# A change to a kernel

A Trainium2 kernel in raw Bass. Each change is traced through the code before it is run; then its result is given, and at the end why.

## The inputs

From the reference program:

~~~python
kernel_name = 'mk_seq_preln_d1_jaxref_r8_e61fa3'
~~~

The reference program's inputs, by name, type and shape:

~~~text
L0_attn_chunk: float32 [16, 512, 128]
L0_attn_Wq: float32 [128, 128]
L0_attn_bq: float32 [128]
L0_attn_Wk: float32 [128, 128]
L0_attn_bk: float32 [128]
L0_attn_Wv: float32 [128, 128]
L0_attn_bv: float32 [128]
L0_attn_Wo: float32 [128, 128]
L0_attn_bo: float32 [128]
L0_ffn_gate_w: float32 [8, 128]
L0_ffn_gate_b: float32 [8]
L0_ffn_w1: float32 [8, 256, 128]
L0_ffn_b1: float32 [8, 256]
L0_ffn_w3: float32 [8, 256, 128]
L0_ffn_b3: float32 [8, 256]
L0_ffn_w2: float32 [8, 128, 128]
L0_ffn_b2: float32 [8, 128]
L0_ffn_sw1: float32 [256, 128]
L0_ffn_sb1: float32 [256]
L0_ffn_sw3: float32 [256, 128]
L0_ffn_sb3: float32 [256]
L0_ffn_sw2: float32 [128, 128]
L0_ffn_sb2: float32 [128]
~~~

## The kernel

This version passes the check below. Parts that the changes do not touch are left out, as marked.

~~~python
from contextlib import ExitStack
import concourse.bass as bass
from concourse import mybir
F32 = mybir.dt.float32
F32R = mybir.dt.float32r
BF16 = mybir.dt.bfloat16
U32 = mybir.dt.uint32
I32 = mybir.dt.int32
ACT = mybir.ActivationFunctionType
ALU = mybir.AluOpType
AX_X = mybir.AxisListType.X
P = 128
D = 128
TOK = 512
CH = TOK // P
NR = 8
NE = NR + 1
TOP_K = 2
LIMIT = 7.0
LN_EPS = 1e-5
DEN_EPS = 1e-6
LO = 32
C_BUP, C_BQ, C_BK, C_BV, C_SB2, N_COL = 0, 4 * NE, 4 * NE + 1, 4 * NE + 2, 4 * NE + 3, 4 * NE + 4
ROW = D + 2
W_DOWN, W_B2, W_BIAS, W_ALL = 4 * P, 4 * P + D, 4 * P + 2 * D, 4 * P + 2 * D + 4
OFF = [(0, 1), (0, 2), (0, 3), (2, 3), (1, 2), (1, 3)]
Q = TOK // CH
HELD = 6
FULL = 12
MIXED = 7
ONE_BANK = 8
EARLY = 9
NO = 9
NW = 5
def block_kernel(nc, x_in, w_up, w_down, attn_w, cols, rows, gate_w, b2rows, out):
    T = x_in.shape[0]
    NB = T // TOK
    REGION = T + Q
    NF = (TOP_K * T - NR * (TOK - 1) + TOK - 1) // TOK
    LEFT = TOP_K * T - NF * TOK
    NGR = ((LEFT + NR * (Q - 1)) // Q + CH - 1) // CH
    NQ = NGR * CH
    NS = NQ - LEFT // Q
    NG = NR + 1
    ROWS = NR * REGION + NS * Q
    DUMP = TOP_K * T
    x_b = x_in.rearrange("(b c p) d -> b p c d", c=CH, p=P)
    out_b = out.rearrange("(b c p) d -> b p c d", c=CH, p=P)
    disp = nc.dram_tensor("disp", [ROWS, ROW], F32, kind="Internal").ap()
    res = nc.dram_tensor("res", [DUMP + (NR + NS) * Q, D], F32, kind="Internal").ap()
    pad = nc.dram_tensor("pad", [NR * Q, ROW], F32, kind="Internal").ap()
    wpack = nc.dram_tensor("wpack", [P, NE, W_ALL], F32, kind="Internal").ap()
# ... lines 53 to 61 left out
    R = len(order)
    place_of = {unit: r for r, unit in enumerate(order)}
    FIRST_GROUP = place_of["g", 0]
    NU = len(units)
    with ExitStack() as ctx:
        def sb(name, shape, dt=F32):
            return ctx.enter_context(nc.sbuf_tensor(name, shape, dt))
        def sem(name):
            return ctx.enter_context(nc.semaphore(name))
# ... lines 71 to 78 left out
        gate_sb = sb("gate_sb", [P, NR])
        shared_w = sb("shared_w", [P, W_DOWN + D])
        ident, causal, ones = sb("ident", [P, P]), sb("causal", [P, P]), sb("ones", [P, P])
        before_bf, ones_bf = sb("before_bf", [P, P], BF16), sb("ones_bf", [P, P], BF16)
        before_f = sb("before_f", [P, P])
        expert_id = sb("expert_id", [P, NR])
        acc = sb("acc", [P, NB * CH, D])
        ynT = sb("ynT", [P, T])
        slot = sb("slot", [P, NB, TOP_K, CH], U32)
        stats, mv = sb("stats", [P, 2, CH, 6]), sb("mv", [P, 2, CH, 2])
        ve, log_ve, seed = sb("ve", [P, 2, CH]), sb("log_ve", [P, 2, CH]), sb("seed", [P, 2, CH])
        newton, newton2 = sb("newton", [P, 2, CH]), sb("newton2", [P, 2, CH])
        rstd, shift = sb("rstd", [P, 2, CH]), sb("shift", [P, 2, CH])
        arena = sb("arena", [P, 8 * TOK])
        xn = arena[:, 0:TOK].rearrange("p (c d) -> p c d", d=D)
        xnT, q_exp, q_relu, qf, k_exp, k_relu, kf = [arena[:, i * TOK:(i + 1) * TOK] for i in range(1, 8)]
        back_low = [arena[:, 2 * i * TOK:2 * (i + 1) * TOK].rearrange("p (c k d) -> p c k d", k=TOP_K, d=D) for i in range(4)]
        v1 = [sb(f"v1_{i}", [P, CH, D + 1]) for i in range(2)]
        a_all = sb("a_all", [P, 10, P])
        a_diag, a_off = a_all[:, 0:CH], a_all[:, CH:]
        rden = sb("rden", [P, CH])
        ynb_all = sb("ynb_all", [P, 3, TOP_K, CH, ROW])
        ynb = [ynb_all[:, i] for i in range(3)]
        r_max, r_lg, r_ex = sb("r_max", [P, CH]), sb("r_lg", [P, CH, NR]), sb("r_ex", [P, CH, NR])
        r_sum, r_inv, r_sc = sb("r_sum", [P, CH]), sb("r_inv", [P, CH]), sb("r_sc", [P, CH, NR])
        r_b, r_top = sb("r_b", [P, CH, NR]), sb("r_top", [P, CH, 8])
        r_idx = sb("r_idx", [P, CH, 8], U32)
        onehot = sb("onehot", [P, TOP_K, CH, NR], BF16)
        chosen = sb("chosen", [P, CH + 1, NR], BF16)
        r_pos = sb("r_pos", [P, CH, NR])
        r_sel, r_selw = sb("r_sel", [P, TOP_K, CH, NR]), sb("r_selw", [P, TOP_K, CH, NR])
        base = [sb(f"base{i}", [P, NR]) for i in range(2)]
        region = [sb(f"region{i}", [1, NG]) for i in range(3)]
        upto = sb("upto", [1, NR])
        below = sb("below", [1, NR])
# ... lines 114 to 118 left out
        earlier = sb("earlier", [1, NG, NR])
        ahead = sb("ahead", [1, NG, NR])
        first = sb("first", [1, NG])
        start = sb("start", [1, NG])
        step = sb("step", [1, NG])
# ... lines 124 to 130 left out
        tab_row = sb("tab_row", [1, NF + NQ], I32)
        wt = [sb(f"wt{i}", [P, W_ALL]) for i in range(NW - 1)] + [a_all[:].rearrange("p k t -> p (k t)")[:, 0:W_ALL]]
        ynb_flat = ynb_all[:].rearrange("p b k c d -> p (b k c d)")
        wq = [space[:, 0:CH * W_ALL].rearrange("p (q w) -> p q w", w=W_ALL) for space in (arena, ynb_flat)]
        xg_all = sb("xg_all", [P, 8, CH, ROW])
        xg = [xg_all[:, i] for i in range(8)]
# ... lines 137 to 140 left out
        xT = [sb(f"xT{i}", [P, TOK]) for i in range(2)]
        h3 = [[sb(f"h3{i}{h}", [P, TOK]) for h in "gl"] for i in range(2)]
        gate_act = [sb(f"gate_act{i}", [P, TOK]) for i in range(2)]
        glu = [sb(f"glu{i}", [P, TOK]) for i in range(2)]
        lin = [sb(f"lin{i}", [P, TOK]) for i in range(2)]
        act = [sb(f"act{i}", [P, TOK]) for i in range(2)]
        o_sb = [sb(f"o_sb{i}", [P, CH, D]) for i in range(NO)]
        bank = [ctx.enter_context(nc.psum_tensor(f"bank{k}", [P, TOK], F32)) for k in range(8)]
        x_loaded = [sem(f"x_loaded{n}") for n in range(NB)]
        c_loaded, aw_loaded, g_loaded, sw_loaded = sem("c_loaded"), sem("aw_loaded"), sem("g_loaded"), sem("sw_loaded")
        w_packed = sem("w_packed")
        pool_const, dve_const, act_const, const_mm = sem("pool_const"), sem("dve_const"), sem("act_const"), sem("const_mm")
        norm_step, log_done, seed_done, newton_step, rstd_done, xn_ready, yn_ready = sem("norm_step"), sem("log_done"), sem("seed_done"), sem("newton_step"), sem("rstd_done"), sem("xn_ready"), sem("yn_ready")
        t1_mm, xnT_ready, k_mm, q_mm, v_mm = sem("t1_mm"), sem("xnT_ready"), sem("k_mm"), sem("q_mm"), sem("v_mm")
        k_act, q_act, qk_ready, v_ready = sem("k_act"), sem("q_act"), sem("qk_ready"), sem("v_ready")
        diag_mm, off_mm, off2_mm = sem("diag_mm"), sem("off_mm"), sem("off2_mm")
        diag_ready, off_ready, off2_ready = sem("diag_ready"), sem("off_ready"), sem("off2_ready")
        num_mm, rden_ready, y_ready = sem("num_mm"), sem("rden_ready"), sem("y_ready")
        t2_mm, ynT_ready, lg_mm, lg_ready, ex_ready = sem("t2_mm"), sem("ynT_ready"), sem("lg_mm"), sem("lg_ready"), sem("ex_ready")
        max_done, route_step, onehot_ready, chosen_ready, place_mm = sem("max_done"), sem("route_step"), sem("onehot_ready"), sem("chosen_ready"), sem("place_mm")
        place_step, slot_ready = sem("place_step"), sem("slot_ready")
        copied = [sem(f"copied{i}") for i in range(3)]
        id_done = sem("id_done")
        sent = [sem(f"sent{i}") for i in range(3)]
        tab_step, pad_tab, tile_tab, padded, spared, pad_zero, pad_ids, pad_kept = sem("tab_step"), sem("pad_tab"), sem("tile_tab"), sem("padded"), sem("spared"), sem("pad_zero"), sem("pad_ids"), sem("pad_kept")
        wq_in = [sem(f"wq_in{i}") for i in range(2)]
        wt_in = [sem(f"wt_in{i}") for i in range(NW)]
        xg_in = [sem(f"xg_in{i}") for i in range(8)]
        xT_mm, xT_ready = sem("xT_mm"), sem("xT_ready")
        up_mm, h3_copied, h_used = sem("up_mm"), sem("h3_copied"), sem("h_used")
        ga_ready, glu_ready, lin_ready, act_ready = sem("ga_ready"), sem("glu_ready"), sem("lin_ready"), sem("act_ready")
        down_mm, biased, rows_done = sem("down_mm"), sem("biased"), sem("rows_done")
        scattered = [sem(f"scattered{i}") for i in range(NO)]
        back_in = [sem(f"back_in{i}") for i in range(8)]
        left_ready = sem("left_ready")
        summed, first_added, stored = sem("summed"), sem("first_added"), sem("stored")
        early_out, late_out = sem("early_out"), sem("late_out")
        def x_chunks(n):
            return acc[:, CH * n:CH * (n + 1)]
        def unit_of(r):
            return units.index(order[r])
        def unit_of_tile(j):
            return units.index(("t", j))
        def unit_of_group(g):
            return units.index(("g", g))
        def unit_of_batch(n):
            return units.index(("s", n))
        def xT_bank(r):
            return bank[6 if r < ONE_BANK else 6 + r % 2]
        def xg_loaded(r):
            return sum(16 if order[i][0] == "t" else 16 * CH for i in range(r % 8, r + 1, 8))
        def yn_bank(n):
            return bank[3 if n < NB - 2 else 6]
        def sent_in(n):
            return 16 * TOP_K * CH * (n // 3 + 1)
        def scattered_in(j):
            return 16 * CH * (j // NO + 1)
        def norms_of(r):
            return slice(0 if r < NB else 1, 2 if r >= 3 else 1)
        def biases(u, k):
            kind, i = units[u]
            if kind == "s":
                return [(slice(0, TOK), col[:, k:k + 1])]
            if kind == "t":
                return [(slice(0, TOK), wt[i % NW][:, W_BIAS + k:W_BIAS + k + 1])]
            return [(slice(c * Q, (c + 1) * Q), wq[i % 2][:, c, W_BIAS + k:W_BIAS + k + 1]) for c in range(CH)]
        block = ctx.enter_context(nc.Block())
        @block.sync
        def _(sp):
# ... lines 210 to 226 left out
            def second_copy(n):
                sp.wait_ge(yn_ready, n + 1)
                b = n % 3
                sp.dma_start(ynb[b][:, 1, :, 0:D], ynb[b][:, 0, :, 0:D]).then_inc(copied[b], 16)
            for n in range(NB - 2):
                second_copy(n)
                if n == 3:
                    sp.wait_ge(pad_ids, 1)
                    sp.dma_start(pad.rearrange("(s p) d -> p s d", p=P), pad_src[:, 0:NR]).then_inc(pad_kept, 16)
                    sp.dma_start(disp[NR * REGION:].rearrange("(s p) d -> p s d", p=P), pad_src[:, NR:]).then_inc(spared, 16)
            def expert_in(dst, i):
                r = sp.value_load(tab_e[0:1, i:i + 1], min_val=1, max_val=NR)
                return sp.dma_start(dst, wpack[:, bass.ds(r, 1)].rearrange("p e w -> p (e w)"))
# ... lines 240 to 254 left out
            def tokens_in(r):
                kind, i = order[r]
                if r >= 8:
                    sp.wait_ge(rows_done, unit_of(r - 8) + 1)
                if kind == "t":
                    at = sp.value_load(tab_row[0:1, i:i + 1], min_val=0, max_val=NR * REGION - TOK)
                    sp.dma_start(xg[r % 8], disp[bass.ds(at, TOK)].rearrange("(p c) d -> p c d", c=CH)).then_inc(xg_in[r % 8], 16)
                else:
                    for c in range(CH):
                        e = NF + CH * i + c
                        at = sp.value_load(tab_row[0:1, e:e + 1], min_val=0, max_val=ROWS - Q)
                        sp.dma_start(xg[r % 8][:, c], disp[bass.ds(at, Q)]).then_inc(xg_in[r % 8], 16)
# ... lines 267 to 296 left out
            def wait_out(n):
                if n < EARLY:
                    sp.wait_ge(early_out, n + 1)
                else:
                    sp.wait_ge(late_out, n - EARLY + 1)
            def results_in(n):
                if n >= 8:
                    wait_out(n - 8)
                sp.dma_start(back[n % 8][:], res_b[n]).then_inc(back_in[n % 8], 16)
# ... lines 306 to 316 left out
        def _(act_e):
            act_e.preload_act_table_set("natural_log_exp_and_others")
            def seed_of(r):
                has = norms_of(r)
                act_e.wait_ge(norm_step, 3 * r + 3)
                act_e.activation(log_ve[:, has], ve[:, has], ACT.Ln).then_inc(log_done, 1)
                act_e.wait_ge(log_done, r + 1)
                if r > 0:
                    act_e.wait_ge(rstd_done, r)
                act_e.activation(seed[:, has], log_ve[:, has], ACT.Exp, scale=-0.5).then_inc(seed_done, 1)
            seed_of(0)
            act_e.wait_ge(const_mm, 1)
            act_e.activation(wov[:], bank[1][:, 0:D], ACT.Copy).then_inc(act_const, 1)
            act_e.activation(bias_row[:], bank[1][0:LO + 1, D:3 * D].rearrange("p (k d) -> p k d", d=D), ACT.Copy).then_inc(act_const, 1)
            act_e.wait_ge(dve_const, 2)
            act_e.activation(bias_hl[:], bias_row[:], ACT.Copy)
            act_e.activation(eps_hl[:], eps_row[:], ACT.Copy).then_inc(act_const, 1)
            act_e.wait_ge(pool_const, 4)
            act_e.activation(pair[:], pair_f[:], ACT.Copy).then_inc(act_const, 1)
            def norm1(n):
                act_e.wait_ge(rstd_done, n + 1)
                if n > 0:
                    act_e.wait_ge(t1_mm, n)
                for c in range(CH):
                    i = act_e.activation(xn[:, c], acc[:, CH * n + c], ACT.Identity, bias=shift[:, 0, c:c + 1],
                                         scale=rstd[:, 0, c:c + 1])
                i.then_inc(xn_ready, 1)
            def to_xnT(n):
                act_e.wait_ge(t1_mm, n + 1)
                if n > 0:
                    act_e.wait_ge(v_mm, n)
                act_e.activation(xnT, bank[6][:], ACT.Copy).then_inc(xnT_ready, 1)
            def feature(n):
                act_e.wait_ge(k_mm, n + 1)
                if n > 0:
                    act_e.wait_ge(qk_ready, 2 * n)
                act_e.activation(k_exp, bank[1][:], ACT.Exp, bias=col[:, C_BK:C_BK + 1])
                act_e.activation(k_relu, bank[1][:], ACT.Relu, bias=col[:, C_BK:C_BK + 1]).then_inc(k_act, 1)
                act_e.wait_ge(q_mm, n + 1)
                act_e.activation(q_exp, bank[2][:], ACT.Exp, bias=col[:, C_BQ:C_BQ + 1])
                act_e.activation(q_relu, bank[2][:], ACT.Relu, bias=col[:, C_BQ:C_BQ + 1]).then_inc(q_act, 1)
            def to_v1(n):
                act_e.wait_ge(v_mm, n + 1)
                if n > 1:
                    act_e.wait_ge(num_mm, 2 * (n - 1))
                act_e.activation(v1[n % 2][:, :, 0:D], bank[3][:].rearrange("p (c d) -> p c d", d=D), ACT.Copy).then_inc(v_ready, 1)
            def to_a_off(n):
                act_e.wait_ge(off_mm, n + 1)
                if n > 0:
                    act_e.wait_ge(num_mm, 2 * n)
                act_e.activation(a_off[:, 0:4], bank[0][:].rearrange("p (k t) -> p k t", t=P), ACT.Copy).then_inc(off_ready, 1)
                act_e.wait_ge(off2_mm, n + 1)
                act_e.activation(a_off[:, 4:6], bank[2][:, 0:2 * P].rearrange("p (k t) -> p k t", t=P),
                                 ACT.Copy).then_inc(off2_ready, 1)
            def norm2(n):
                b = n % 3
                act_e.wait_ge(rstd_done, n + 4)
                if n >= 3:
                    act_e.wait_ge(sent[b], sent_in(n - 3))
                for c in range(CH):
                    i = act_e.activation(ynb[b][:, 0, c, 0:D], acc[:, CH * n + c], ACT.Identity, bias=shift[:, 1, c:c + 1],
                                         scale=rstd[:, 1, c:c + 1])
                i.then_inc(yn_ready, 1)
            def to_ynT(n):
                act_e.wait_ge(t2_mm, n + 1)
                act_e.activation(ynT[:, n * TOK:(n + 1) * TOK], yn_bank(n)[:], ACT.Copy).then_inc(ynT_ready, 1)
            def route_exp(n):
                act_e.wait_ge(lg_ready, n + 1)
                act_e.activation(r_ex[:], r_lg[:], ACT.Exp).then_inc(ex_ready, 1)
            def copy_h3(u, half):
                if u >= 2:
                    act_e.wait_ge(h_used, 2 * (u - 2) + half + 1)
                act_e.wait_ge(up_mm, 4 * u + 2 * half + 1)
                for part, bias in biases(u, 2 * half):
                    i = act_e.activation(h3[u % 2][half][:, part], bank[2 * half][:, part], ACT.Identity, bias=bias)
                i.then_inc(h3_copied, 1)
            def to_xT(u):
                r = place_of[units[u]]
                act_e.wait_ge(xT_mm, r + 1)
                if u >= 2:
                    act_e.wait_ge(up_mm, 4 * (u - 1))
                act_e.activation(xT[u % 2][:], xT_bank(r)[:], ACT.Copy).then_inc(xT_ready, 1)
            def gelu(u):
                act_e.wait_ge(ga_ready, u + 1)
                if u >= 2:
                    act_e.wait_ge(act_ready, u - 1)
                act_e.activation(glu[u % 2][:], gate_act[u % 2][:], ACT.Gelu_apprx_sigmoid).then_inc(glu_ready, 1)
            norm1(0)
            to_xnT(0)
            seed_of(1)
            for i in range(NB):
                feature(i)
                if i >= 2:
                    norm2(i - 2)
                to_v1(i)
                if i + 1 < NB:
                    norm1(i + 1)
                if i >= 2:
                    to_ynT(i - 2)
                if i + 1 < NB:
                    to_xnT(i + 1)
                seed_of(i + 2)
                to_a_off(i)
                if i >= 2:
                    route_exp(i - 2)
            norm2(NB - 2)
            to_ynT(NB - 2)
            route_exp(NB - 2)
            to_xT(0)
            seed_of(NB + 2)
            copy_h3(0, 0)
            norm2(NB - 1)
            copy_h3(0, 1)
            to_ynT(NB - 1)
            route_exp(NB - 1)
            gelu(0)
            to_xT(1)
            for u in range(1, NU):
                copy_h3(u, 0)
                if u + 1 < NU and units[u + 1][0] != "s":
                    to_xT(u + 1)
                copy_h3(u, 1)
                gelu(u)
        @block.vector
        def _(dve):
            def per_expert(small):
                return small.unsqueeze(2).to_broadcast([P, CH, NR])
            def norm_stats(r, part):
                first, second, has = r < NB, r >= 3, norms_of(r)
                if part == 0 and first:
                    dve.wait_ge(x_loaded[r], 16)
                    for c in range(CH):
# ... lines 449 to 451 left out
                if part == 1:
                    if second:
                        dve.wait_ge(y_ready, r - 2)
                        for c in range(CH):
# ... lines 456 to 462 left out
                    dve.wait_ge(norm_step, 3 * r + 2)
                    dve.tensor_scalar(ve[:, has], mv[:, has, :, 1], LN_EPS, None, ALU.add).then_inc(norm_step, 1)
            def rsqrt(r):
                has = norms_of(r)
                dve.wait_ge(seed_done, r + 1)
                dve.scalar_tensor_tensor(newton[:, has], ve[:, has], -0.5, seed[:, has], ALU.mult, ALU.mult).then_inc(newton_step, 1)
                dve.wait_ge(newton_step, 3 * r + 1)
                dve.tensor_tensor(newton2[:, has], newton[:, has], seed[:, has], ALU.mult).then_inc(newton_step, 1)
                if r > 0:
                    dve.wait_ge(xn_ready, min(r, NB))
                if r > 3:
                    dve.wait_ge(yn_ready, r - 3)
                dve.wait_ge(newton_step, 3 * r + 2)
                dve.scalar_tensor_tensor(rstd[:, has], newton2[:, has], 1.5, seed[:, has], ALU.add, ALU.mult).then_inc(newton_step, 1)
                dve.wait_ge(newton_step, 3 * r + 3)
                dve.scalar_tensor_tensor(shift[:, has], mv[:, has, :, 0], -1.0, rstd[:, has], ALU.mult, ALU.mult).then_inc(rstd_done, 1)
            def features(n):
                if n > 0:
                    dve.wait_ge(off2_mm, n)
                dve.wait_ge(k_act, n + 1)
                dve.scalar_tensor_tensor(kf, k_exp, 1.0, k_relu, ALU.min, ALU.add).then_inc(qk_ready, 1)
                dve.wait_ge(q_act, n + 1)
                dve.scalar_tensor_tensor(qf, q_exp, 1.0, q_relu, ALU.min, ALU.add).then_inc(qk_ready, 1)
            def diagonal(n):
                dve.wait_ge(diag_mm, n + 1)
                if n > 0:
                    dve.wait_ge(num_mm, 2 * n)
                dve.tensor_tensor(a_diag, bank[1][:].rearrange("p (c t) -> p c t", t=P),
                                  causal[:].unsqueeze(1).to_broadcast([P, CH, P]), ALU.mult).then_inc(diag_ready, 1)
            def residual(n):
                o = [bank[4 + g][:, 0:2 * (D + 1)].rearrange("p (c d) -> p c d", d=D + 1) for g in range(2)]
                for g in range(2):
                    dve.wait_ge(num_mm, 2 * n + g + 1)
                    i = dve.reciprocal(rden[:, 2 * g:2 * g + 2], o[g][:, :, D])
                i.then_inc(rden_ready, 1)
                dve.wait_ge(rden_ready, n + 1)
                for c in range(CH):
                    i = dve.scalar_tensor_tensor(acc[:, CH * n + c], o[c // 2][:, c % 2, 0:D], rden[:, c:c + 1],
                                                 acc[:, CH * n + c], ALU.mult, ALU.add)
                i.then_inc(y_ready, 1)
            def route_logits(n):
                dve.wait_ge(lg_mm, n + 1)
                lg = bank[7][:, 0:CH * NR].rearrange("p (c r) -> p c r", r=NR)
                dve.reduce_max(r_max[:], lg, AX_X).then_inc(max_done, 1)
                dve.wait_ge(max_done, n + 1)
                dve.tensor_tensor(r_lg[:], lg, per_expert(r_max[:]), ALU.subtract).then_inc(lg_ready, 1)
            def route_choice(n):
# ... lines 510 to 516 left out
                dve.tensor_tensor(r_b[:], r_sc[:], row[:, D:D + NR].unsqueeze(1).to_broadcast([P, CH, NR]),
                                  ALU.add).then_inc(route_step, 1)
                dve.wait_ge(route_step, 6 * n + 4)
                for c in range(CH):
# ... lines 521 to 531 left out
                if n > 0:
                    dve.wait_ge(place_mm, n)
                dve.tensor_tensor(chosen[:, 0:CH], onehot[:, 0], onehot[:, 1], ALU.add).then_inc(chosen_ready, 1)
            def route_place(n):
                dve.wait_ge(onehot_ready, n + 1)
# ... lines 537 to 543 left out
                dve.tensor_tensor(base[1 - n % 2][:], bank[7][:, 64 + CH * NR:64 + (CH + 1) * NR], base[n % 2][:],
                                  ALU.add).then_inc(place_step, 1)
                dve.wait_ge(place_step, 3 * n + 2)
                dve.tensor_tensor(r_sel[:], onehot[:], r_pos[:].unsqueeze(1).to_broadcast([P, TOP_K, CH, NR]),
# ... lines 548 to 554 left out
            def table(part, stages):
# ... lines 556 to 561 left out
                def across(small, shape):
                    return small.unsqueeze(2).to_broadcast(shape)
                if 0 in stages:
                    dve.wait_ge(place_step, 3 * (NB if part else NB - HELD))
                    if part:
                        dve.wait_ge(left_ready, part)
# ... lines 568 to 575 left out
                if 1 in stages:
# ... lines 577 to 579 left out
                    dve.wait_ge(tab_step, done + 4)
                    dve.reduce_sum(first[:], ahead[:], AX_X).then_inc(tab_step, 1)
                    dve.wait_ge(tab_step, done + 5)
                    dve.scalar_tensor_tensor(start[:], first[:], -float(size), region[part][:], ALU.mult, ALU.add)
                    dve.tensor_tensor(reached[:, 0:k], across(tile_no[:, 0:k], [1, k, NG]),
                                      first[:].unsqueeze(1).to_broadcast([1, k, NG]), ALU.is_ge).then_inc(tab_step, 1)
                if 2 in stages:
                    dve.wait_ge(tab_step, done + 6)
# ... lines 588 to 591 left out
                    dve.tensor_tensor(reached_step[:, 0:k], reached[:, 0:k], step[:].unsqueeze(1).to_broadcast([1, k, NG]), ALU.mult)
                    dve.tensor_scalar(tab_e[:, some], tile_e[:, 0:k], float(NR), None, ALU.min).then_inc(tab_step, 1)
                    dve.wait_ge(tab_step, done + 8)
                    dve.reduce_sum(tile_row[:, 0:k], reached_step[:, 0:k], AX_X).then_inc(tab_step, 1)
                    dve.wait_ge(tab_step, done + 9)
                    dve.scalar_tensor_tensor(tab_row[:, some], tile_no[:, 0:k], float(size), tile_row[:, 0:k], ALU.mult,
                                             ALU.add).then_inc(tile_tab, 1)
                if 3 in stages:
                    dve.tensor_tensor(upto[:], first[:, 0:NR], tiles[:], ALU.add)
                    dve.tensor_scalar(below[:], first[:, 0:NR], float(k), None, ALU.min).then_inc(tab_step, 1)
                    dve.wait_ge(tab_step, done + 10)
                    dve.scalar_tensor_tensor(taken[:], upto[:], float(k), below[:], ALU.min, ALU.subtract).then_inc(tab_step, 1)
                    dve.wait_ge(tab_step, done + 11)
                    dve.scalar_tensor_tensor(region[part + 1][:, 0:NR], taken[:], float(TOK), region[part][:, 0:NR], ALU.mult,
                                             ALU.add).then_inc(left_ready, 1)
            def gate(u):
                r = u % 2
                dve.wait_ge(h3_copied, 2 * u + 1)
                dve.wait_ge(up_mm, 4 * u + 2)
                if u >= 2:
                    dve.wait_ge(glu_ready, u - 1)
                for part, bias in biases(u, 1):
                    i = dve.scalar_tensor_tensor(gate_act[r][:, part], bank[1][:, part], bias, h3[r][0][:, part], ALU.add, ALU.mult)
                i.then_inc(h_used, 1)
                dve.wait_ge(h_used, 2 * u + 1)
                dve.tensor_scalar(gate_act[r][:], gate_act[r][:], LIMIT, None, ALU.min).then_inc(ga_ready, 1)
            def linear(u):
                r = u % 2
                dve.wait_ge(h3_copied, 2 * u + 2)
                dve.wait_ge(up_mm, 4 * u + 4)
                for part, bias in biases(u, 3):
                    i = dve.scalar_tensor_tensor(lin[r][:, part], bank[3][:, part], bias, h3[r][1][:, part], ALU.add, ALU.mult)
                i.then_inc(h_used, 1)
                dve.wait_ge(h_used, 2 * u + 2)
                dve.tensor_scalar(lin[r][:], lin[r][:], LIMIT, -LIMIT, ALU.min, ALU.max).then_inc(lin_ready, 1)
            def activate(u):
                r = u % 2
                dve.wait_ge(lin_ready, u + 1)
                dve.wait_ge(glu_ready, u + 1)
                if u >= 2:
                    dve.wait_ge(down_mm, u - 1)
                dve.scalar_tensor_tensor(act[r][:], lin[r][:], 1.0, glu[r][:], ALU.add, ALU.mult).then_inc(act_ready, 1)
            def take_rows(u):
                kind, i = units[u]
                dve.wait_ge(down_mm, u + 1)
                got = bank[4 + u % 2][:].rearrange("p (c d) -> p c d", d=D)
                if kind == "s":
                    dve.tensor_tensor(x_chunks(i), got, x_chunks(i), ALU.add).then_inc(rows_done, 1)
                else:
                    r = place_of[kind, i]
# ... lines 642 to 644 left out
                    dve.tensor_copy(ids_of[:, r % 16], xg[r % 8][:, :, D].bitcast(U32))
                    dve.tensor_tensor(o_sb[r % NO][:], got, b2, ALU.add).then_inc(biased, 1)
                    dve.wait_ge(biased, r + 1)
                    dve.tensor_tensor(o_sb[r % NO][:], o_sb[r % NO][:], xg[r % 8][:, :, D + 1:].to_broadcast([P, CH, D]),
                                      ALU.mult).then_inc(rows_done, 1)
            def add_choice(n, k):
                if k == 0:
                    dve.wait_ge(back_in[n % 8], 16 * (n // 8 + 1))
                    dve.wait_ge(rows_done, unit_of_batch(n) + 1)
                else:
                    dve.wait_ge(first_added, n - EARLY + 1)
                dve.tensor_tensor(x_chunks(n), x_chunks(n), back[n % 8][:, :, k], ALU.add).then_inc(late_out if k else first_added, 1)
            dve.wait_ge(c_loaded, 32)
            dve.tensor_copy(wide[:, 0], col[:, C_BV:C_BV + 1].to_broadcast([P, P]))
# ... lines 659 to 668 left out
            dve.wait_ge(act_const, 2)
            dve.tensor_tensor(bias_row[:, 0], bias_row[:, 0], row[0:LO + 1, 0:D], ALU.add).then_inc(dve_const, 1)
            dve.wait_ge(dve_const, 2)
            dve.wait_ge(act_const, 3)
# ... lines 673 to 732 left out
        def _(pool):
            pool.memset(ident[:], 0.0).then_inc(pool_const, 1)
            pool.memset(causal[:], 1.0).then_inc(pool_const, 1)
            pool.memset(ones[:], 1.0).then_inc(pool_const, 1)
# ... lines 737 to 740 left out
            def ids(n):
                b = n % 3
                if n >= 3:
                    pool.wait_ge(sent[b], sent_in(n - 3))
                pool.iota(ynb[b][:, :, :, D].bitcast(U32), pattern=[[1, TOP_K], [TOP_K, CH]], base=TOP_K * TOK * n,
                          channel_multiplier=TOP_K * CH).then_inc(id_done, 1)
            def send(n, g):
                b, k = n % 3, g // 2
                if g == 0:
                    pool.wait_ge(slot_ready, n + 1)
                    pool.wait_ge(id_done, n + 1)
                if g == 2:
                    pool.wait_ge(copied[b], 16 * (n // 3 + 1))
                for c in range(2 * (g % 2), 2 * (g % 2) + 2):
                    pool.indirect_dma_start(out=disp, out_offset=bass.IndirectOffsetOnAxis(ap=slot[:, n, k, c:c + 1], axis=0),
                                            in_=ynb[b][:, k, c], in_offset=None).then_inc(sent[b], 16)
            def scatter(j):
                pool.wait_ge(rows_done, unit_of(j) + 1)
                for c in range(CH):
                    pool.indirect_dma_start(out=res,
                                            out_offset=bass.IndirectOffsetOnAxis(ap=ids_of[:, j % 16, c:c + 1], axis=0),
                                            in_=o_sb[j % NO][:, c], in_offset=None).then_inc(scattered[j % NO], 16)
            def add_pair(n):
                pool.wait_ge(back_in[n % 8], 16 * (n // 8 + 1))
                pool.tensor_tensor(back[n % 8][:, :, 0], back[n % 8][:, :, 0], back[n % 8][:, :, 1], ALU.add).then_inc(summed, 1)
            def add_routed(n):
                pool.wait_ge(summed, n + 1)
                pool.wait_ge(rows_done, unit_of_batch(n) + 1)
                pool.tensor_tensor(x_chunks(n), x_chunks(n), back[n % 8][:, :, 0], ALU.add).then_inc(early_out, 1)
            pool.affine_select(out=causal[:], in_=causal[:], compare_op=ALU.is_ge, fill=0.0, base=0,
                               pattern=[[1, P]], channel_multiplier=-1).then_inc(pool_const, 1)
            pool.memset(v1[0][:, :, D], 1.0)
            pool.memset(v1[1][:, :, D], 1.0).then_inc(pool_const, 1)
            pool.affine_select(out=before_f[:], in_=ones[:], compare_op=ALU.is_ge, fill=0.0, base=-1,
                               pattern=[[1, P]], channel_multiplier=-1).then_inc(pool_const, 1)
            pool.memset(chosen[:], 0.0).then_inc(pool_const, 1)
            pool.iota(expert_id[:], pattern=[[1, NR]], base=0, channel_multiplier=0,
                      allow_small_or_imprecise_dtypes=True).then_inc(pool_const, 1)
            pool.iota(base[0][:], pattern=[[REGION, NR]], base=0, channel_multiplier=0,
                      allow_small_or_imprecise_dtypes=True).then_inc(pool_const, 1)
            pool.iota(fills[:], pattern=[[0, NR], [TOK, NB]], base=0, channel_multiplier=0,
                      allow_small_or_imprecise_dtypes=True)
# ... lines 783 to 820 left out
        def _(pe):
            def transposes(dst, src):
                for c in range(CH):
                    i = pe.transpose(dst[:, c * P:(c + 1) * P], src(c), ident[:])
                return i
            def bias_rows(dst, which):
                pe.matmul(dst, pair[:], bias_hl[:, which].unsqueeze(1).to_broadcast([LO + 1, CH, D]), start=True, stop=False)
            pe.wait_ge(aw_loaded, 16)
            pe.wait_ge(dve_const, 1)
            pe.wait_ge(pool_const, 5)
            pe.matmul(bank[1][:, 0:D], attn_sb[:, 2], attn_sb[:, 3], start=True, stop=True)
            pe.matmul(bank[1][:, D:2 * D], wide[:, 0], attn_sb[:, 3], start=True, stop=True)
            pe.matmul(bank[1][:, 2 * D:3 * D], wide[:, 1], ident[:], start=True, stop=True).then_inc(const_mm, 1)
            def turn_xn(n):
                pe.wait_ge(xn_ready, n + 1)
                transposes(bank[6], lambda c: xn[:, c]).then_inc(t1_mm, 1)
            def numerator(n, g):
                if g == 0:
                    pe.wait_ge(v_ready, n + 1)
                    pe.wait_ge(diag_ready, n + 1)
                    pe.wait_ge(off_ready, n + 1)
                    pe.wait_ge(off2_ready, n + 1)
                    if n > 0:
                        pe.wait_ge(y_ready, n)
                pe.matmul(bank[4 + g][:, 0:2 * (D + 1)], pair[:], eps_hl[:].rearrange("p g d -> p (g d)"), start=True, stop=False)
                for c in range(2 * g, 2 * g + 2):
                    dst = bank[4 + g][:, (c % 2) * (D + 1):(c % 2 + 1) * (D + 1)]
                    for s in range(c + 1):
                        w = a_diag[:, c] if s == c else a_off[:, OFF.index((s, c))]
                        i = pe.matmul(dst, w, v1[n % 2][:, s], start=False, stop=(c % 2 == 1 and s == c))
                i.then_inc(num_mm, 1)
            def project(n):
                pe.wait_ge(xnT_ready, n + 1)
                if n > 0:
                    pe.wait_ge(diag_ready, n)
                pe.matmul(bank[1][:], attn_sb[:, 1], xnT, start=True, stop=True).then_inc(k_mm, 1)
                if n > 0:
                    pe.wait_ge(off2_ready, n)
                pe.matmul(bank[2][:], attn_sb[:, 0], xnT, start=True, stop=True).then_inc(q_mm, 1)
                if n > 0:
                    pe.wait_ge(v_ready, n)
                if n > 2:
                    pe.wait_ge(ynT_ready, n - 2)
                bias_rows(bank[3][:].rearrange("p (c d) -> p c d", d=D), 0)
                for c in range(CH):
                    i = pe.matmul(bank[3][:, c * D:(c + 1) * D], xnT[:, c * P:(c + 1) * P], wov[:], start=False, stop=(c == CH - 1))
                i.then_inc(v_mm, 1)
            def place(n):
                if n == 0:
                    pe.wait_ge(dve_const, 4)
                pe.wait_ge(chosen_ready, n + 1)
                dst = bank[7][:, 64:64 + (CH + 1) * NR]
                oh = chosen[:].rearrange("p c r -> p (c r)")
                pe.matmul(dst, before_bf[:], oh, start=True, stop=False)
                for g in range(1, CH + 1):
                    i = pe.matmul(dst[:, g * NR:], ones_bf[:], oh[:, 0:(CH + 1 - g) * NR], start=False, stop=(g == CH))
                i.then_inc(place_mm, 1)
            def scores(n):
                def block_of(dst, s, t, width=1):
                    return pe.matmul(dst, kf[:, s * P:(s + 1) * P], qf[:, t * P:(t + width) * P], start=True, stop=True)
                pe.wait_ge(qk_ready, 2 * n + 2)
                for c in range(CH):
                    i = block_of(bank[1][:, c * P:(c + 1) * P], c, c)
                i.then_inc(diag_mm, 1)
                if n > 0:
                    pe.wait_ge(off_ready, n)
                block_of(bank[0][:, 0:3 * P], 0, 1, 3)
                block_of(bank[0][:, 3 * P:4 * P], 2, 3).then_inc(off_mm, 1)
                block_of(bank[2][:, 0:2 * P], 1, 2, 2).then_inc(off2_mm, 1)
            def turn_yn(n):
                pe.wait_ge(yn_ready, n + 1)
                if n < NB - 2:
                    pe.wait_ge(v_ready, n + 3)
                else:
                    pe.wait_ge(xnT_ready, NB)
                if n == NB - 1:
                    pe.wait_ge(xT_ready, 1)
                if n > 0:
                    pe.wait_ge(ynT_ready, n)
                transposes(yn_bank(n), lambda c: ynb[n % 3][:, 0, c, 0:D]).then_inc(t2_mm, 1)
            def logits(n):
                if n == 0:
                    pe.wait_ge(g_loaded, 16)
                pe.wait_ge(ynT_ready, n + 1)
                if n > 0:
                    pe.wait_ge(place_step, 3 * n - 1)
                for c in range(CH):
                    t = n * TOK + c * P
                    i = pe.matmul(bank[7][:, c * NR:(c + 1) * NR], ynT[:, t:t + P], gate_sb[:], start=True, stop=True)
                i.then_inc(lg_mm, 1)
            def up(u, k):
                kind, i = units[u]
                if k == 0:
                    if kind == "s" and i == 0:
                        pe.wait_ge(sw_loaded, 32)
                    if kind == "t":
# ... lines 917 to 921 left out
                if u > 0:
                    pe.wait_ge(h_used if k % 2 else h3_copied, 2 * u - 1 + k // 2)
                if kind == "g":
                    for c in range(CH):
# ... lines 926 to 930 left out
                x = ynT[:, i * TOK:(i + 1) * TOK] if kind == "s" else xT[u % 2][:]
                pe.matmul(bank[k][:], w[:, k * P:(k + 1) * P], x, start=True, stop=True).then_inc(up_mm, 1)
            def turn_tile(u):
                r = place_of[units[u]]
                pe.wait_ge(xg_in[r % 8], xg_loaded(r))
                if r == 0:
                    pe.wait_ge(ynT_ready, NB - 1)
                if r == 1:
                    pe.wait_ge(ynT_ready, NB)
                if r >= 1:
                    pe.wait_ge(xT_ready, r if r <= ONE_BANK else r - 1)
                transposes(xT_bank(r), lambda c: xg[r % 8][:, c, 0:D]).then_inc(xT_mm, 1)
            def down(u):
# ... lines 944 to 950 left out
                for c in range(CH):
                    w = shared_w if kind == "s" else wt[i % NW] if kind == "t" else wq[i % 2][:, c]
                    m = pe.matmul(bank[4 + r][:, c * D:(c + 1) * D], act[r][:, c * P:(c + 1) * P], w[:, W_DOWN:W_DOWN + D],
                                  start=(kind != "s"), stop=(kind != "s" or c == CH - 1))
# ... lines 955 to 957 left out
            turn_xn(0)
            for i in range(NB):
                project(i)
                if i >= 3:
                    place(i - 3)
                if i >= 1:
                    numerator(i - 1, 0)
                    numerator(i - 1, 1)
                if i >= 2:
                    turn_yn(i - 2)
                if i + 1 < NB:
                    turn_xn(i + 1)
                scores(i)
                if i >= 2:
                    logits(i - 2)
            place(NB - 3)
            turn_yn(NB - 2)
            numerator(NB - 1, 0)
            logits(NB - 2)
            numerator(NB - 1, 1)
            turn_tile(0)
            up(0, 0)
            up(0, 1)
            place(NB - 2)
            up(0, 2)
            up(0, 3)
            turn_yn(NB - 1)
            logits(NB - 1)
            turn_tile(1)
            up(1, 0)
            up(1, 1)
# ... lines 989 to 994 left out
            for u in range(2, NU):
                up(u, 0)
                up(u, 1)
                if u + 1 < NU and units[u + 1][0] != "s":
                    turn_tile(u + 1)
                up(u, 2)
# ... lines 1001 to 1003 left out
def kernel(**inputs):
# ... lines 1005 to 1011 left out
    def up(name):
        w = _np.concatenate([a[ffn + "s" + name][None], a[ffn + name]])
        return w.reshape(w.shape[0], -1, 2, w.shape[2]).transpose(3, 0, 2, 1)
    def up_bias(name):
        b = _np.concatenate([a[ffn + "s" + name][None], a[ffn + name]])
        return b.reshape(b.shape[0], -1, 2).transpose(1, 0, 2)
# ... lines 1018 to 1030 left out
    args = [nc.dram_tensor(k, v.shape, _mybir.dt.from_np(v.dtype), kind="ExternalInput").ap()
            for k, v in arrays.items()]
    args.append(nc.dram_tensor("out", arrays["in_x"].shape, _mybir.dt.float32, kind="ExternalOutput").ap())
# ... lines 1034 to 1037 left out
~~~

## The check

Each version is built for the chip and then run in the instruction-level simulator with its race detector on. The run must end, and the outputs must be finite and agree with the reference within bounds. A version can fail by a data race, a semaphore race, a deadlock, NaN or inf, wrong values, a read of memory that it has not written, or a refusal by the build. The simulator fills memory that was never written with NaN and refuses most reads of bytes that still belong to an earlier tile.

## Change 1, to the kernel above

~~~diff
--- before.py
+++ after.py
@@ -23,7 +23,6 @@
 C_BUP, C_BQ, C_BK, C_BV, C_SB2, N_COL = 0, 4 * NE, 4 * NE + 1, 4 * NE + 2, 4 * NE + 3, 4 * NE + 4
 ROW = D + 2
 W_DOWN, W_B2, W_BIAS, W_ALL = 4 * P, 4 * P + D, 4 * P + 2 * D, 4 * P + 2 * D + 4
-OFF = [(0, 1), (0, 2), (0, 3), (2, 3), (1, 2), (1, 3)]
 Q = TOK // CH
 HELD = 6
 FULL = 12
@@ -91,11 +90,13 @@
         rstd, shift = sb("rstd", [P, 2, CH]), sb("shift", [P, 2, CH])
         arena = sb("arena", [P, 8 * TOK])
         xn = arena[:, 0:TOK].rearrange("p (c d) -> p c d", d=D)
-        xnT, q_exp, q_relu, qf, k_exp, k_relu, kf = [arena[:, i * TOK:(i + 1) * TOK] for i in range(1, 8)]
+        xnT, q_exp, q_relu, qf0, kf, k_relu, qf1 = [arena[:, i * TOK:(i + 1) * TOK] for i in range(1, 8)]
+        qf, k_exp = [qf0, qf1], kf
         back_low = [arena[:, 2 * i * TOK:2 * (i + 1) * TOK].rearrange("p (c k d) -> p c k d", k=TOP_K, d=D) for i in range(4)]
         v1 = [sb(f"v1_{i}", [P, CH, D + 1]) for i in range(2)]
         a_all = sb("a_all", [P, 10, P])
-        a_diag, a_off = a_all[:, 0:CH], a_all[:, CH:]
+        a_diag, a_pair, k_rows = a_all[:, 0:CH], a_all[:, CH:CH + 2], a_all[:, CH + 2:CH + 4]
+        state = a_all[:].rearrange("p k t -> p (k t)")[:, 2 * CH * P:2 * CH * P + D + 1]
         rden = sb("rden", [P, CH])
         ynb_all = sb("ynb_all", [P, 3, TOP_K, CH, ROW])
         ynb = [ynb_all[:, i] for i in range(3)]
@@ -153,8 +154,8 @@
         norm_step, log_done, seed_done, newton_step, rstd_done, xn_ready, yn_ready = sem("norm_step"), sem("log_done"), sem("seed_done"), sem("newton_step"), sem("rstd_done"), sem("xn_ready"), sem("yn_ready")
         t1_mm, xnT_ready, k_mm, q_mm, v_mm = sem("t1_mm"), sem("xnT_ready"), sem("k_mm"), sem("q_mm"), sem("v_mm")
         k_act, q_act, qk_ready, v_ready = sem("k_act"), sem("q_act"), sem("qk_ready"), sem("v_ready")
-        diag_mm, off_mm, off2_mm = sem("diag_mm"), sem("off_mm"), sem("off2_mm")
-        diag_ready, off_ready, off2_ready = sem("diag_ready"), sem("off_ready"), sem("off2_ready")
+        diag_mm, pair_mm, state_mm = sem("diag_mm"), sem("pair_mm"), sem("state_mm")
+        diag_ready, pair_ready, state_ready = sem("diag_ready"), sem("pair_ready"), sem("state_ready")
         num_mm, rden_ready, y_ready = sem("num_mm"), sem("rden_ready"), sem("y_ready")
         t2_mm, ynT_ready, lg_mm, lg_ready, ex_ready = sem("t2_mm"), sem("ynT_ready"), sem("lg_mm"), sem("lg_ready"), sem("ex_ready")
         max_done, route_step, onehot_ready, chosen_ready, place_mm = sem("max_done"), sem("route_step"), sem("onehot_ready"), sem("chosen_ready"), sem("place_mm")
@@ -355,19 +356,22 @@
                 act_e.wait_ge(q_mm, n + 1)
                 act_e.activation(q_exp, bank[2][:], ACT.Exp, bias=col[:, C_BQ:C_BQ + 1])
                 act_e.activation(q_relu, bank[2][:], ACT.Relu, bias=col[:, C_BQ:C_BQ + 1]).then_inc(q_act, 1)
+            def to_state(n):
+                act_e.wait_ge(state_mm, n + 1)
+                if n > 0:
+                    act_e.wait_ge(num_mm, 2 * n)
+                act_e.activation(state, bank[0][:, 0:D + 1], ACT.Copy).then_inc(state_ready, 1)
             def to_v1(n):
                 act_e.wait_ge(v_mm, n + 1)
                 if n > 1:
                     act_e.wait_ge(num_mm, 2 * (n - 1))
                 act_e.activation(v1[n % 2][:, :, 0:D], bank[3][:].rearrange("p (c d) -> p c d", d=D), ACT.Copy).then_inc(v_ready, 1)
-            def to_a_off(n):
-                act_e.wait_ge(off_mm, n + 1)
+            def to_pairs(n):
+                act_e.wait_ge(pair_mm, n + 1)
                 if n > 0:
                     act_e.wait_ge(num_mm, 2 * n)
-                act_e.activation(a_off[:, 0:4], bank[0][:].rearrange("p (k t) -> p k t", t=P), ACT.Copy).then_inc(off_ready, 1)
-                act_e.wait_ge(off2_mm, n + 1)
-                act_e.activation(a_off[:, 4:6], bank[2][:, 0:2 * P].rearrange("p (k t) -> p k t", t=P),
-                                 ACT.Copy).then_inc(off2_ready, 1)
+                    act_e.wait_ge(state_mm, n)
+                act_e.activation(a_all[:, CH:2 * CH], bank[0][:].rearrange("p (k t) -> p k t", t=P), ACT.Copy).then_inc(pair_ready, 1)
             def norm2(n):
                 b = n % 3
                 act_e.wait_ge(rstd_done, n + 4)
@@ -406,6 +410,8 @@
             seed_of(1)
             for i in range(NB):
                 feature(i)
+                if i >= 1:
+                    to_state(i - 1)
                 if i >= 2:
                     norm2(i - 2)
                 to_v1(i)
@@ -416,9 +422,10 @@
                 if i + 1 < NB:
                     to_xnT(i + 1)
                 seed_of(i + 2)
-                to_a_off(i)
+                to_pairs(i)
                 if i >= 2:
                     route_exp(i - 2)
+            to_state(NB - 1)
             norm2(NB - 2)
             to_ynT(NB - 2)
             route_exp(NB - 2)
@@ -477,12 +484,12 @@
                 dve.wait_ge(newton_step, 3 * r + 3)
                 dve.scalar_tensor_tensor(shift[:, has], mv[:, has, :, 0], -1.0, rstd[:, has], ALU.mult, ALU.mult).then_inc(rstd_done, 1)
             def features(n):
-                if n > 0:
-                    dve.wait_ge(off2_mm, n)
                 dve.wait_ge(k_act, n + 1)
                 dve.scalar_tensor_tensor(kf, k_exp, 1.0, k_relu, ALU.min, ALU.add).then_inc(qk_ready, 1)
                 dve.wait_ge(q_act, n + 1)
-                dve.scalar_tensor_tensor(qf, q_exp, 1.0, q_relu, ALU.min, ALU.add).then_inc(qk_ready, 1)
+                if n > 1:
+                    dve.wait_ge(num_mm, 2 * (n - 1))
+                dve.scalar_tensor_tensor(qf[n % 2], q_exp, 1.0, q_relu, ALU.min, ALU.add).then_inc(qk_ready, 1)
             def diagonal(n):
                 dve.wait_ge(diag_mm, n + 1)
                 if n > 0:
@@ -838,25 +845,36 @@
                 if g == 0:
                     pe.wait_ge(v_ready, n + 1)
                     pe.wait_ge(diag_ready, n + 1)
-                    pe.wait_ge(off_ready, n + 1)
-                    pe.wait_ge(off2_ready, n + 1)
+                    pe.wait_ge(pair_ready, n + 1)
                     if n > 0:
                         pe.wait_ge(y_ready, n)
+                else:
+                    pe.wait_ge(state_ready, n + 1)
+                first, second = [bank[4 + g][:, h * (D + 1):(h + 1) * (D + 1)] for h in range(2)]
+                c, v = 2 * g, v1[n % 2]
                 pe.matmul(bank[4 + g][:, 0:2 * (D + 1)], pair[:], eps_hl[:].rearrange("p g d -> p (g d)"), start=True, stop=False)
-                for c in range(2 * g, 2 * g + 2):
-                    dst = bank[4 + g][:, (c % 2) * (D + 1):(c % 2 + 1) * (D + 1)]
-                    for s in range(c + 1):
-                        w = a_diag[:, c] if s == c else a_off[:, OFF.index((s, c))]
-                        i = pe.matmul(dst, w, v1[n % 2][:, s], start=False, stop=(c % 2 == 1 and s == c))
-                i.then_inc(num_mm, 1)
+                pe.matmul(first, a_diag[:, c], v[:, c], start=False, stop=False)
+                pe.matmul(second, a_pair[:, g], v[:, c], start=False, stop=False)
+                if g == 1:
+                    pe.matmul(first, qf[n % 2][:, c * P:(c + 1) * P], state, start=False, stop=False)
+                    pe.matmul(second, qf[n % 2][:, (c + 1) * P:(c + 2) * P], state, start=False, stop=False)
+                pe.matmul(second, a_diag[:, c + 1], v[:, c + 1], start=False, stop=True).then_inc(num_mm, 1)
+            def sum_state(n):
+                pe.wait_ge(pair_ready, n + 1)
+                pe.wait_ge(v_ready, n + 1)
+                dst = bank[0][:, 0:D + 1]
+                pe.matmul(dst, k_rows[:, 0], v1[n % 2][:, 0], start=True, stop=False)
+                pe.matmul(dst, k_rows[:, 1], v1[n % 2][:, 1], start=False, stop=True).then_inc(state_mm, 1)
             def project(n):
                 pe.wait_ge(xnT_ready, n + 1)
                 if n > 0:
                     pe.wait_ge(diag_ready, n)
                 pe.matmul(bank[1][:], attn_sb[:, 1], xnT, start=True, stop=True).then_inc(k_mm, 1)
                 if n > 0:
-                    pe.wait_ge(off2_ready, n)
+                    pe.wait_ge(q_act, n)
                 pe.matmul(bank[2][:], attn_sb[:, 0], xnT, start=True, stop=True).then_inc(q_mm, 1)
+                if n > 0:
+                    sum_state(n - 1)
                 if n > 0:
                     pe.wait_ge(v_ready, n)
                 if n > 2:
@@ -876,17 +894,18 @@
                     i = pe.matmul(dst[:, g * NR:], ones_bf[:], oh[:, 0:(CH + 1 - g) * NR], start=False, stop=(g == CH))
                 i.then_inc(place_mm, 1)
             def scores(n):
-                def block_of(dst, s, t, width=1):
-                    return pe.matmul(dst, kf[:, s * P:(s + 1) * P], qf[:, t * P:(t + width) * P], start=True, stop=True)
+                def block_of(dst, s, t):
+                    return pe.matmul(dst, kf[:, s * P:(s + 1) * P], qf[n % 2][:, t * P:(t + 1) * P], start=True, stop=True)
                 pe.wait_ge(qk_ready, 2 * n + 2)
                 for c in range(CH):
                     i = block_of(bank[1][:, c * P:(c + 1) * P], c, c)
                 i.then_inc(diag_mm, 1)
                 if n > 0:
-                    pe.wait_ge(off_ready, n)
-                block_of(bank[0][:, 0:3 * P], 0, 1, 3)
-                block_of(bank[0][:, 3 * P:4 * P], 2, 3).then_inc(off_mm, 1)
-                block_of(bank[2][:, 0:2 * P], 1, 2, 2).then_inc(off2_mm, 1)
+                    pe.wait_ge(state_ready, n)
+                for c in range(2):
+                    pe.transpose(bank[0][:, (2 + c) * P:(3 + c) * P], kf[:, c * P:(c + 1) * P], ident[:])
+                block_of(bank[0][:, 0:P], 0, 1)
+                block_of(bank[0][:, P:2 * P], 2, 3).then_inc(pair_mm, 1)
             def turn_yn(n):
                 pe.wait_ge(yn_ready, n + 1)
                 if n < NB - 2:
@@ -970,6 +989,7 @@
                 scores(i)
                 if i >= 2:
                     logits(i - 2)
+            sum_state(NB - 1)
             place(NB - 3)
             turn_yn(NB - 2)
             numerator(NB - 1, 0)
~~~

### Trace

1. The diff in order.
- `OFF` is deleted.
- Arena names are remapped: slot 4 is `qf0`, slot 5 is `kf` and also `k_exp`, slot 6 is `k_relu`, slot 7 is `qf1`. `a_off` becomes `a_pair` (blocks 4-5) and `k_rows` (blocks 6-7), and `state` is columns 1024-1152 of `a_all`.
- Semaphores `off_mm`, `off2_mm`, `off_ready`, `off2_ready` go; `pair_mm`, `state_mm`, `pair_ready`, `state_ready` come.
- ACT: `to_state` is new (bank 0, 129 columns) and `to_pairs` replaces `to_a_off`; both are placed in the loop, with `to_state(NB - 1)` after it.
- DVE `features`: the `off2_mm` wait goes, a `num_mm` wait comes, and `qf` alternates.
- PE: `numerator` is rewritten, `sum_state` is added, `project` waits on `q_act`, `scores` transposes `kf`, and the tail calls `sum_state(NB - 1)`.

2. Space and names. No allocation changes. `state` spans 2*4*128 = 1024 up to 1153 of 10*128 = 1280 columns, so it is in bounds and misses blocks 4-7 (512-1023). Every printed use of an old name is replaced. Hidden lines are unchanged, so they are taken to read none of them.

3. Can ACT overwrite `kf` through `k_exp` while PE still reads it? For batch n, `feature` waits `k_mm >= n + 1`, and that matmul is issued in `project(n)` after all of `scores(n-1)`. The Trainium skill (TensorE: Matmul & The Clock Gate) states that matmuls start and complete in program order; a transpose is a matmul in transpose mode. So at n = 1, `k_mm` = 2 proves that the diagonal blocks, both transposes and both pair blocks of batch 0 have read `kf`. ACT against the DVE write of batch n-1 is held by `act_e.wait_ge(qk_ready, 2 * n)`. The same edges replace the removed `off2_mm` wait before DVE writes `kf`, through `k_act`.

4. `scalar_tensor_tensor(kf, k_exp, 1.0, k_relu, ...)` now has output equal to its first input. The access patterns are identical element for element, not shifted, and a two-tensor operation has no mode that splits one source over two ports. Each element is read before its own result lands.

5. `qf[n % 2]` lives longer: `scores(n)` and `numerator(n, 1)` both read it. The write for n = 2 goes to slot 4, last read by `numerator(0, 1)`; `dve.wait_ge(num_mm, 2 * (n - 1))` gives 2, which is exactly both halves of batch 0. For n = 3 it asks 4, covering batch 1 in slot 7. The increment sits on the last matmul of the half, after both `state` products. n = 0 and 1 meet fresh slots.

6. Bank 0 over one batch. `scores(n)` waits `state_ready >= n`, so the previous state copy has finished reading. Transposes fill columns 256-511, pair blocks 0-255, all without accumulation, and `pair_mm` is on the last. `to_pairs(n)` reads the bank after `pair_mm >= n + 1`. `sum_state(n)` waits `pair_ready >= n + 1` before its `start=True` matmul over columns 0-128, then adds one more; `to_state` reads after `state_mm`. Every change of hands between PE and ACT has a semaphore.

7. SBUF targets of those copies. `to_pairs(n)` overwrites blocks 4-7: `a_pair` readers are `numerator(n-1)`, closed by `num_mm >= 2n`; `k_rows` readers are `sum_state(n-1)`, closed by `state_mm >= n`. `to_state(n)` overwrites `state`, read by `numerator(n-1, 1)`: `num_mm >= 2n` covers it. First reads follow `pair_ready` and `state_ready` waits.

8. Does the arithmetic match? The blocks have lhsT `kf` of s and rhs `qf` of t, giving [s, t]; as stationary operand they yield t rows. g = 0 gives chunk 0 its diagonal, chunk 1 block (0,1) plus its diagonal. g = 1 gives chunk 2 its diagonal plus `qf`·`state`; chunk 3 block (2,3), `state` and its diagonal. Transposed `kf` has tokens on partitions, so `state` is the sum over chunks 0 and 1 of k outer v, and column D carries the key sum for the denominator. Old (0,2), (0,3), (1,2), (1,3) are thus covered once each. The eps matmul starts all 258 columns; nothing later in the bank restarts them. Operands are F32 as before.

9. The ones column of `v1` is now read earlier, by `sum_state(0)` in `project(1)`, before `numerator(0)`. Could its Pool write be unordered? The old first read had `v_ready`, `diag_ready` and the off waits. `project(1)` waits `diag_ready >= 1` first, and `sum_state` adds `v_ready` and `pair_ready`. Those carry the same ACT and DVE history as before; the removed off waits were on ACT copies at the same place as `to_pairs`.

10. Banks 1 and 2. Bank 2 now holds only q, and `q_act >= n` marks its last ACT read. Bank 1 keeps `diag_ready`. At the end, `up(0, 0)` writes bank 0 after `numerator(NB-1, 1)` waited `state_ready >= NB`; `up(0, 2)` follows `scores(NB-1)`, whose `qk_ready >= 2*NB` lies behind the last `q_act`.

11. Is there a cycle? In trip i, PE does k, q, then `sum_state(i-1)`, needing `pair_ready` i and `v_ready` i, both from ACT trip i-1. ACT does `feature(i)`, fed by the k and q already issued, then `to_state(i-1)`, needing `state_mm` i and `num_mm` 2(i-1), the latter from PE trip i-1. That releases `numerator(i-1, 1)`, then `scores(i)`, then `to_pairs(i)` with `num_mm` 2i. For i = 1: `state_mm` 1, no `num_mm` wait; then `num_mm` 2 before `to_pairs(1)`. DVE `features(i)` wants `num_mm` 2(i-1), made in PE trip i-1. Numerator i-2 needs `y_ready` i-2, from residual i-3. At the tail, PE issues `sum_state(NB-1)` before `turn_yn(NB-2)`, and ACT does `to_state(NB-1)` before `norm2(NB-2)`: no crossing. The DVE main loop's order is left out.

12. Reuse of aliased space. `wq[0]` covers columns 0-3087 of the arena (4 * 772), which leaves slot 7, 3584-4095, untouched. If NB is even, the late read in `numerator(NB-1, 1)` is of `qf1`, outside it; `qf0` ends with `scores` and `numerator` of NB-2, earlier in PE order than `scores(NB-1)`. `back_low[3]` does cover slot 7 but loads results, much later. `wt[4]` takes `a_all` columns 0-771, not `state`, and its `k_rows` overlap is read before the last numerator. The guarding waits lie in omitted lines.

13. Weighing. The riskiest new access is ACT's write of `k_exp` over the `kf` that PE reads, closed by `act_e.wait_ge(k_mm, n + 1)`. No printed line opens a race, cycle or wrong sum; the remaining doubt is the unseen guard on arena reuse. A pass is forecast.

Verdict before the run: it passes the check (chance of passing: 88 in 100).

### Result

The version passed the check.

## Why change 1 passed

A near version failed with a data race:

~~~text
PsumBankConflict: PSUM bank conflict (core 0): DVE READ(bank7) and the earlier PE WRITE(bank7) both use PSUM bank 7, partitions 0-31, and nothing orders them: the earlier instruction is PE instruction #100 and engine DVE is only synchronized with PE instructions through #96.
Prior Instruction I-7048 :  PE Matmult out=[dt.float32@bank7_set+128:[[512, 128], [1, 129]]] in=[dt.float32@v1_0_set+129:[[516, 128], [1, 129]], dt.float32@a_all_set+896:[[1280, 128], [1, 128]]] start_tensor_calc=False stop_tensor_calc=True tile_size=(128, 128) tile_position=(0, 0)  update:S[state_mm]++1
[cut]
~~~

From that version to this one:

~~~diff
--- before.py
+++ after.py
@@ -361,5 +361,5 @@
                 if n > 0:
                     act_e.wait_ge(num_mm, 2 * n)
-                act_e.activation(state, bank[7][:, P:P + D + 1], ACT.Copy).then_inc(state_ready, 1)
+                act_e.activation(state, bank[0][:, 0:D + 1], ACT.Copy).then_inc(state_ready, 1)
             def to_v1(n):
                 act_e.wait_ge(v_mm, n + 1)
@@ -863,7 +863,5 @@
                 pe.wait_ge(pair_ready, n + 1)
                 pe.wait_ge(v_ready, n + 1)
-                if n > 0:
-                    pe.wait_ge(state_ready, n)
-                dst = bank[7][:, P:P + D + 1]
+                dst = bank[0][:, 0:D + 1]
                 pe.matmul(dst, k_rows[:, 0], v1[n % 2][:, 0], start=True, stop=False)
                 pe.matmul(dst, k_rows[:, 1], v1[n % 2][:, 1], start=False, stop=True).then_inc(state_mm, 1)
@@ -904,5 +902,5 @@
                 i.then_inc(diag_mm, 1)
                 if n > 0:
-                    pe.wait_ge(pair_ready, n)
+                    pe.wait_ge(state_ready, n)
                 for c in range(2):
                     pe.transpose(bank[0][:, (2 + c) * P:(3 + c) * P], kf[:, c * P:(c + 1) * P], ident[:])
~~~

The place where it could most easily have broken is the PSUM home of the new k-v sum. `sum_state` writes 129 columns, and `dst = bank[0][:, 0:D + 1]` puts them in a bank whose attention-phase users are only PE and ACT. Each handover there has a wait: `to_pairs` on `pair_mm`, `sum_state` on `pair_ready`, `to_state` on `state_mm`, and `scores` on `state_ready` before it refills the bank.

The near version used `bank[7][:, P:P + D + 1]`. DVE also reads bank 7: `route_logits` takes its first 32 columns, and the printed read in `route_place` takes columns 96 to 103. Columns 128 to 256 are disjoint from those, but the message judges by bank and partitions. PE #100, the second matmul of `sum_state` (`a_all_set+896` is `k_rows[:, 1]`, and it updates `state_mm`), was still unordered with a DVE read, because DVE had synchronized with PE only through #96. The `pair_ready`, `v_ready` and `state_ready` waits in that version order PE behind ACT, not against this reader. Which DVE read it was is not named; likely a routing read.

The rule comes from the message and from the PSUM page of the Trainium skill: two engines on one bank and quadrant need ordering, even at different columns.

The trace in hindsight. The forecast was right. Step 6 decided it: it follows bank 0 through transposes, pair blocks, copy, sum and state copy, and finds a semaphore at each change between PE and ACT. It does not remark that DVE stays out of that bank, which is what the near version's bank 7 lacked. Step 13 ranked the `kf` overwrite as riskiest; `k_mm` does close it.

Step 2 (hidden uses of old names), step 11 (the DVE main loop's order) and step 12 (guards on arena and `a_all` reuse) rested on left-out lines. The pass settles those doubts for the simulated run; on the chip they are not run.

To carry over. When a change gives a PSUM bank a new accumulation, list every engine that touches that bank, at any column, and find the semaphore that orders each pair; disjoint columns do not separate them.
